# A change to a kernel

A Trainium2 kernel in Tile for eight cores. Each change is traced through the code before it is run; then its result is given, and at the end why.

## The inputs

From the reference program:

~~~python
kernel_name = 'mk_metaformer_d1_conv_nchw768_r4_2f63f2'
_drawn_inputs = setup_float32
def setup_float32(seed: int=0):
    np.random.seed(seed)
    _w = jnp.asarray
    def _rec_inputs():
        import jax
        import jax.numpy as jnp
        _gk = jax.random.key(0)
        x = -0.0002221 + 1 * jax.random.normal(jax.random.fold_in(_gk, 1), (8, 192, 16, 16), jnp.float32)
        return x
    x = _rec_inputs()
    def _L0_conv_setup():
        import jax, jax.numpy as jnp
        import numpy as np
        K = 7
        PAD = K // 2
        EPS = 1e-12
        def _offsets():
            offs = []
            offs += [(i, i) for i in range(K)]
            offs += [(i, K // 2) for i in range(K)]
            offs += [(i, K - 1 - i) for i in range(K)]
            offs += [(K // 2, i) for i in range(K)]
            return offs
        key = jax.random.key(0)
        k1, k2, k3 = jax.random.split(key, 3)
        B, C, H, W = (8, 192, 16, 16)
        OUT_C = 192
        feature = jax.random.normal(k1, (B, C, H, W), dtype=jnp.float32)
        conv_w = jax.random.normal(k2, (OUT_C, C + 4 * K), dtype=jnp.float32) * 0.02
        conv_b = jax.random.normal(k3, (OUT_C,), dtype=jnp.float32) * 0.02
        return {'feature': feature, 'conv_w': conv_w, 'conv_b': conv_b}
    _L0_conv_all = _L0_conv_setup()
    _L0_conv_in = {k: v for k, v in _L0_conv_all.items() if k in ('conv_w', 'conv_b')}
    del _L0_conv_all
    def _L0_ffn_setup():
        import jax, jax.numpy as jnp
        import numpy as np
        E = 8
        TOP_K = 2
        CAP_RATIO = 1.2
        key = jax.random.key(0)
        k1, k2, k3, k4 = jax.random.split(key, 4)
        B, L, D, H = (2, 512, 192, 512)
        x = jax.random.normal(k1, (B, L, D), dtype=jnp.float32)
        Wg = jax.random.normal(k2, (D, E), dtype=jnp.float32) * 0.02
        W1 = jax.random.normal(k3, (E, D, 2 * H), dtype=jnp.float32) * 0.02
        W2 = jax.random.normal(k4, (E, H, D), dtype=jnp.float32) * 0.02
        return {'x': x, 'Wg': Wg, 'W1': W1, 'W2': W2}
    _L0_ffn_all = _L0_ffn_setup()
    _L0_ffn_in = {k: v for k, v in _L0_ffn_all.items() if k in ('Wg', 'W1', 'W2')}
    del _L0_ffn_all
    return {'x': x, 'L0_conv_conv_w': _L0_conv_in['conv_w'], 'L0_conv_conv_b': _L0_conv_in['conv_b'], 'L0_ffn_Wg': _L0_ffn_in['Wg'], 'L0_ffn_W1': _L0_ffn_in['W1'], 'L0_ffn_W2': _L0_ffn_in['W2']}
def setup_float32(seed=0):
    import zlib
    import numpy as np
    out = dict(_drawn_inputs(seed))
    spreads = {}
    factors = {'L0_conv_conv_b': 2.894, 'L0_ffn_Wg': 5.361, 'L0_ffn_W1': 4.639, 'L0_ffn_W2': 4.642}
    for name, (base, spread) in spreads.items():
        noise = np.random.default_rng([zlib.crc32(name.encode()), seed]).standard_normal(out[name].shape)
        drawn = base * np.exp(spread * noise) if base else spread * noise
        out[name] = jnp.asarray(drawn.astype(out[name].dtype))
    for name, factor in factors.items():
        out[name] = (out[name] * factor).astype(out[name].dtype)
    return out
def setup_inputs():
    return {k: jnp.asarray(v).astype(jnp.bfloat16) for k, v in setup_float32(0).items()}
~~~

## The kernel

This version passes the check below.

~~~python
import numpy as np
import concourse.bass as bass
from concourse import mybir
from concourse.libnrt import PhysicalAddress, get_dma_mask_from_physical, logical_to_physical_core_id
F32 = mybir.dt.float32
BF16 = mybir.dt.bfloat16
U32 = mybir.dt.uint32
ALU = mybir.AluOpType
ACTF = mybir.ActivationFunctionType
POOL = mybir.EngineType.Pool
SP = mybir.EngineType.SP
ORDERED = {mybir.EngineType.PE, mybir.EngineType.DVE, mybir.EngineType.Activation, POOL}
B, C, HW = 8, 192, 256
E, H = 8, 512
CAP = 307
PAD = 52
S = 96
ND = 2
GROUPS = [list(range(8))]
def input_shard_spec():
    return {"x": (("core_a", "core_b", "hbm"), None, None, None)}
def offsets():
    K = 7
    o = [(i, i) for i in range(K)] + [(i, 3) for i in range(K)]
    o += [(i, K - 1 - i) for i in range(K)] + [(3, i) for i in range(K)]
    return [(r - 3, c - 3) for r, c in o]
def valid_table():
    t = np.zeros((128, 2, 28), np.float32)
    for blk in range(2):
        for p in range(128):
            h, w = divmod(blk * 128 + p, 16)
            for k, (dr, dc) in enumerate(offsets()):
                t[p, blk, k] = 0 <= h + dr < 16 and 0 <= w + dc < 16
    return t.reshape(128, 56)
def kernel(tc, ins, outs):
    nc = tc.nc
    x, out = ins["x"], outs[0]
    cw_d, cb_d = ins["L0_conv_conv_w"], ins["L0_conv_conv_b"]
    wg_d, w1_d, w2_d = ins["L0_ffn_Wg"], ins["L0_ffn_W1"], ins["L0_ffn_W2"]
    vt_d = nc.inline_tensor(valid_table(), name="valid_tab")
    with (
        tc.sbuf_pool(name="c", bufs=1) as cp,
        tc.sbuf_pool(name="wk", bufs=3) as wk,
        tc.psum_pool(name="ps", bufs=1) as ps,
        tc.manual_schedule(engines=ORDERED),
    ):
        def bank(i, shape, dtype, name):
            return ps.tile(shape, dtype, name=name, tag=f"b{i}")
        xc = cp.tile([96, 2, 256], BF16, name="xc")
        nc.sync.dma_start(xc[:], x[0].rearrange("(j p) h w -> p j (h w)", p=96))
        cw = cp.tile([96, 2, 220], BF16, name="cw")
        nc.scalar.dma_start(cw[:], cw_d.rearrange("(j p) c -> p j c", p=96))
        wcT = cp.tile([29, 192], BF16, name="wcT")
        nc.sync.dma_start(wcT[28:29, :], cb_d.rearrange("(a c) -> a c", a=1))
        vt = cp.tile([128, 2, 28], F32, name="vt")
        nc.sync.dma_start(vt[:], vt_d[:, :].rearrange("p (b k) -> p b k", b=2))
        w1, w2 = [], []
        def load_expert(e):
            a = cp.tile([128, 3, 512], BF16, name=f"w1_{e}")
            for hlf in range(2):
                nc.sync.dma_start(a[64 * hlf:64 * hlf + 64],
                                  w1_d[e, :, 512 * hlf:512 * hlf + 512].rearrange("(j p) f -> p j f", p=64))
            b = cp.tile([128, 4, 192], BF16, name=f"w2_{e}")
            nc.sync.dma_start(b[:], w2_d[e].rearrange("(p b) d -> p b d", b=4))
            w1.append(a)
            w2.append(b)
        wg = cp.tile([128, 2, 8], BF16, name="wg")
        load_expert(0)
        for e in range(1, E):
            load_expert(e)
            if e == 1:
                nc.sync.dma_start(wg[:, 0, :], wg_d[0:128, :])
                nc.sync.dma_start(wg[0:64, 1, :], wg_d[128:192, :])
        spin = cp.tile([1, 1], F32, name="spin")
        nc.vector.memset(spin[:], 0.0)
        nc.scalar.activation(spin[:], spin[:], ACTF.Silu)
        shift = cp.tile([128, 384], BF16, name="shift")
        nc.vector.memset(shift[:], 1.0)
        nc.gpsimd.affine_select(shift[:], shift[:], [[-1, 384]], ALU.is_equal, 0.0, base=128, channel_multiplier=1)
        ident = shift[:, 128:256]
        prods = cp.tile([96, 13, 2, PAD + 256], BF16, name="prods")
        nc.vector.memset(prods[:, :, :, 0:PAD], 0.0)
        neg1 = cp.tile([96, 96], BF16, name="neg1")
        nc.vector.memset(neg1[:], -1.0)
        cen = cp.tile([96, 96], BF16, name="cen")
        nc.vector.tensor_scalar(cen[:], ident[:96, :96], 192.0, -1.0, op0=ALU.mult, op1=ALU.add)
        ones = cp.tile([128, 256], BF16, name="ones")
        nc.vector.memset(ones[:], 1.0)
        mh = cp.tile([128, 4], F32, name="mh")
        nc.vector.memset(mh[:], -0.5)
        corrT = [cp.tile([29, 128], BF16, name=f"corrT{b}") for b in range(2)]
        for b in range(2):
            nc.vector.memset(corrT[b][:], 1.0)
        nc.gpsimd.memset(prods[:, :, :, PAD + 204:PAD + 256], 0.0)
        lo = cp.tile([128, 2, 256], BF16, name="lo")
        nc.gpsimd.memset(lo[:, :, 192:256], 0.0)
        iota8 = cp.tile([128, 8], F32, name="iota8")
        nc.gpsimd.iota(iota8[:], [[1, 8]], base=0, channel_multiplier=0, allow_small_or_imprecise_dtypes=True)
        def spin_pe(n, i):
            idle = bank(i, [128, 256], F32, "idle")
            for _ in range(n):
                nc.tensor.matmul(idle[:], ones[:, 0:128], ones[:], start=True, stop=True)
        cps = [bank(i, [96, 256], F32, f"cps{i}") for i in range(2)]
        for j in range(2):
            for i in range(2):
                nc.tensor.matmul(cps[j][:], (cen if i == j else neg1)[:], xc[:, i, :], start=(i == 0), stop=(i == 1))
        cc_ = cp.tile([96, 2, 256], BF16, name="cc_")
        nc.scalar.mul(cc_[:, 0, :], cps[0][:], 1.0 / 192)
        nc.vector.tensor_scalar(cc_[:, 1, :], cps[1][:], 1.0 / 192, None, op0=ALU.mult)
        for j in range(2):
            nc.scalar.activation(prods[:, 12, j, PAD:PAD + 256], cps[j][:], ACTF.Square, scale=1.0 / 192)
        WT = cp.tile([96, 2, 192], BF16, name="WT")
        wps = bank(3, [96, 2, 192], BF16, "wps")
        for oj in range(2):
            for j in range(2):
                nc.tensor.transpose(wps[:, j, 96 * oj:96 * oj + 96], cw[:, oj, 96 * j:96 * j + 96], ident[:96, :96])
        nc.scalar.copy(WT[:], wps[:])
        wcps = bank(4, [28, 192], BF16, "wcps")
        for oj in range(2):
            nc.tensor.transpose(wcps[:, 96 * oj:96 * oj + 96], cw[:, oj, 192:220], ident[:96, :96])
        X = [bank(i, [128, 192], F32, f"X{i}") for i in (2, 6)]
        for blk in range(2):
            for j in range(2):
                nc.tensor.matmul(X[blk][:, 96 * j:96 * j + 96], xc[:, j, 128 * blk:128 * blk + 128], ident[:96, :96],
                                 start=(j == 0), stop=True, skip_group_check=True)
        R0 = bank(5, [128, 4], F32, "R0")
        def window(k, n0, j):
            return prods[:, k, j, PAD + n0:PAD + n0 + 128]
        for blk in range(2):
            for j in range(2):
                nc.tensor.matmul(R0[:, 2 + blk:3 + blk], xc[:, j, 128 * blk:128 * blk + 128], ones[:96, 0:1],
                                 start=(j == 0), stop=(j == 1))
        for blk in range(2):
            for j in range(2):
                nc.tensor.matmul(R0[:, blk:blk + 1], window(12, 128 * blk, j), ones[:96, 0:1],
                                 start=(j == 0), stop=(j == 1))
        offs = offsets()
        flat = [dr * 16 + dc for dr, dc in offs]
        half = [(o, s) for o, s in enumerate(flat) if s > 0]
        index = {dd: o for o, dd in enumerate(offs)}
        pooled = [2, 5]
        def product(k):
            o, s = half[k]
            eng = nc.gpsimd if k in pooled else nc.vector
            eng.tensor_tensor(prods[:, k, :, PAD:PAD + 256 - s], cc_[:, :, 0:256 - s], cc_[:, :, s:256], ALU.mult)
        corr = [bank(1, [128, 28], F32, "corr0"), bank(5, [128, 28], F32, "corr1")]
        def product_sums(k, blk):
            o, s = half[k]
            neg = index[(-offs[o][0], -offs[o][1])]
            for col, n0 in ((o, 128 * blk), (neg, 128 * blk - s)):
                for j in range(2):
                    nc.tensor.matmul(corr[blk][:, col:col + 1], window(k, n0, j), ones[:96, 0:1],
                                     start=(j == 0), stop=(j == 1))
        def centre_sums(blk):
            for j in range(2):
                nc.tensor.matmul(corr[blk][:, 3:28:7], window(12, 128 * blk, j), ones[:96, 0:4],
                                 start=(j == 0), stop=(j == 1))
        order = [k for k in range(12) if k not in pooled]
        product(pooled[0])
        for k in order[:4]:
            product(k)
        pw = cp.tile([128, 2, 2], F32, name="pw")
        rq = cp.tile([128, 2, 2], F32, name="rq")
        nc.vector.tensor_scalar(pw[:, 0, :], R0[:, 0:2], 1.0 / 192, 1e-6, op0=ALU.mult, op1=ALU.add)
        nc.vector.tensor_copy(pw[:, 1, :], R0[:, 0:2])
        nc.gpsimd.tensor_tensor(rq[:].rearrange("p a b -> p (a b)"), pw[:].rearrange("p a b -> p (a b)"), mh[:],
                                ALU.pow)
        nm = cp.tile([128, 2], F32, name="nm")
        nc.vector.tensor_scalar(nm[:], R0[:, 2:4], -1.0 / 192, None, op0=ALU.mult)
        product(pooled[1])
        for k in order[4:8]:
            product(k)
        r = rq[:, 0, :]
        q = cp.tile([128, 2, 1], F32, name="q")
        qb = cp.tile([128, 2], BF16, name="qb")
        nrm = cp.tile([128, 2], F32, name="nrm")
        qv = cp.tile([128, 2, 28], F32, name="qv")
        nc.vector.scalar_tensor_tensor(q[:, :, 0], r, 1e12, rq[:, 1, :], ALU.mult, ALU.min)
        nc.vector.tensor_tensor(nrm[:], r, nm[:], ALU.mult)
        nc.vector.tensor_copy(qb[:], q[:, :, 0])
        product(order[8])
        nc.vector.tensor_tensor(qv[:], vt[:], q[:].to_broadcast([128, 2, 28]), ALU.mult)
        product(order[9])
        wsp = bank(3, [128, 192], F32, "wsp")
        for j in range(2):
            nc.tensor.matmul(wsp[:], ones[:96, 0:128], WT[:, j, :], start=(j == 0), stop=(j == 1))
        WX = bank(0, [128, 2, 192], F32, "WX")
        for blk in range(2):
            for j in range(2):
                nc.tensor.matmul(WX[:, blk, :], xc[:, j, 128 * blk:128 * blk + 128], WT[:, j, :],
                                 start=(j == 0), stop=(j == 1))
        centre_sums(0)
        for k in order[:5] + pooled[:1]:
            product_sums(k, 0)
        centre_sums(1)
        for k in order[:3]:
            product_sums(k, 1)
        ws = cp.tile([128, 192], F32, name="ws")
        nc.scalar.copy(ws[:], wsp[:])
        nc.scalar.copy(wcT[0:28, :], wcps[:])
        rwx = [cp.tile([128, 192], F32, name=f"rwx{b}") for b in range(2)]
        rws = [cp.tile([128, 192], F32, name=f"rws{b}") for b in range(2)]
        for blk in range(2):
            nc.scalar.mul(rwx[blk][:], WX[:, blk, :], rq[:, 0, blk:blk + 1])
            nc.scalar.mul(rws[blk][:], ws[:], nrm[:, blk:blk + 1])
            nc.gpsimd.tensor_tensor(rwx[blk][:], rwx[blk][:], rws[blk][:], ALU.add)
        for k in order[5:8]:
            product_sums(k, 0)
        qh = cp.tile([128, 2, 28], F32, name="qh")
        def shifted_q(blk, i):
            qs = bank(i, [128, 28], F32, "qs")
            for o, s in enumerate(flat):
                cross = s > 0 if blk == 0 else s < 0
                near = 128 + s
                far = s if blk == 0 else 256 + s
                nc.tensor.matmul(qs[:, o:o + 1], shift[:, near:near + 128], qb[:, blk:blk + 1], start=True,
                                 stop=not cross, skip_group_check=True)
                if cross:
                    nc.tensor.matmul(qs[:, o:o + 1], shift[:, far:far + 128], qb[:, 1 - blk:2 - blk], start=False,
                                     stop=True, skip_group_check=True)
            nc.vector.tensor_tensor(qh[:, blk, :], qs[:], qv[:, blk, :], ALU.mult)
        shifted_q(0, 7)
        for k in order[8:] + pooled[1:]:
            product_sums(k, 0)
        acc = cp.tile([128, 2, 192], F32, name="acc")
        st = cp.tile([128, 2, 6], F32, name="st")
        mv = cp.tile([128, 2, 2], F32, name="mv")
        r2 = [cp.tile([128, 1], F32, name=f"r2{b}") for b in range(2)]
        nmr = cp.tile([128, 2, 1], F32, name="nmr")
        xln = cp.tile([128, 2, 192], F32, name="xln")
        hh = [cp.tile([128, 256], BF16, name=f"hh{b}") for b in range(2)]
        xT = cp.tile([128, 3, 256], BF16, name="xT")
        lT = cp.tile([128, 2, 256], BF16, name="lT")
        corrm = [cp.tile([128, 28], BF16, name=f"corrm{b}") for b in range(2)]
        def corr_scale(blk):
            nc.vector.tensor_tensor(corrm[blk][:], corr[blk][:], qh[:, blk, :], ALU.mult)
        def corr_turn(blk):
            cT = bank(4 - blk, [28, 128], BF16, "cT")
            nc.tensor.transpose(cT[:], corrm[blk][:], ident)
            nc.scalar.copy(corrT[blk][0:28, :], cT[:])
        def corr_conv(blk):
            nc.tensor.matmul(X[blk][:], corrT[blk][:], wcT[:], start=False, stop=True, skip_group_check=True)
        def y_sum(blk):
            nc.vector.tensor_tensor(acc[:, blk, :], X[blk][:], rwx[blk][:], ALU.add)
        def y_stats(blk):
            nc.vector.bn_stats(st[:, blk, :], acc[:, blk, :])
            y_var(blk)
        def y_var(blk):
            nc.vector.bn_aggr(mv[:, blk, :], st[:, blk, :])
            nc.vector.tensor_scalar(r2[blk][:], mv[:, blk, 1:2], 1e-5, None, op0=ALU.add)
            nc.gpsimd.tensor_tensor(r2[blk][:], r2[blk][:], mh[:, 0:1], ALU.pow)
        def normalize(blk):
            for cols, src in ((slice(0, 192), slice(0, 192)), (slice(192, 256), slice(0, 64))):
                nc.vector.tensor_scalar(hh[blk][:, cols], acc[:, blk, src], mv[:, blk, 0:1], r2[blk][:],
                                        op0=ALU.subtract, op1=ALU.mult)
        def to_channels(blk, i):
            xTp = bank(i, [128, 3, 128], BF16, "xTp")
            for j in range(3):
                nc.tensor.transpose(xTp[:, j, :], hh[blk][:, 64 * j:64 * j + 128], ident)
            nc.vector.tensor_copy(xT[:, :, 128 * blk:128 * blk + 128], xTp[:])
        def low_parts(blk):
            nc.vector.scalar_tensor_tensor(nmr[:, blk, :], mv[:, blk, 0:1], -1.0, r2[blk][:], ALU.mult, ALU.mult)
            nc.scalar.activation(xln[:, blk, :], acc[:, blk, :], ACTF.Identity, bias=nmr[:, blk, :],
                                 scale=r2[blk][:])
            nc.gpsimd.tensor_tensor(lo[:, blk, 0:192], xln[:, blk, :], hh[blk][:, 0:192], ALU.subtract)
        def low_to_channels(blk):
            lTp = bank(5 + blk, [128, 2, 128], BF16, "lTp")
            for j in range(2):
                nc.tensor.transpose(lTp[:, j, :], lo[:, blk, 128 * j:128 * j + 128], ident)
            nc.scalar.copy(lT[:, :, 128 * blk:128 * blk + 128], lTp[:])
        nc.gpsimd.memset(wg[64:128, 1, :], 0.0)
        below = cp.tile([8, 8], BF16, name="below")
        nc.gpsimd.memset(below[:], 2.0)
        nc.gpsimd.affine_select(below[:], below[:], [[1, 8]], ALU.is_gt, 0.0, base=0, channel_multiplier=-1)
        tri = cp.tile([128, 128], BF16, name="tri")
        nc.gpsimd.memset(tri[:], 2.0)
        nc.gpsimd.affine_select(tri[:], tri[:], [[1, 128]], ALU.is_ge, 0.0, base=0, channel_multiplier=-1)
        nc.gpsimd.affine_select(tri[:], tri[:], [[1, 128]], ALU.not_equal, 1.0, base=0, channel_multiplier=-1)
        twos = cp.tile([128, 128], BF16, name="twos")
        nc.gpsimd.memset(twos[:], 2.0)
        slots = cp.tile([128, S], BF16, name="slots")
        nc.gpsimd.iota(slots[:], [[2, S]], base=1, channel_multiplier=0, allow_small_or_imprecise_dtypes=True)
        pid = nc.gpsimd.partition_id()
        lower = cp.tile([8, 1, 128], BF16, name="lower")
        nc.gpsimd.tensor_copy(lower[:], below[:, bass.ds(pid, 1)].unsqueeze(2).to_broadcast([8, 1, 128]))
        lgs = cp.tile([128, 2, 8], F32, name="lgs")
        mx = cp.tile([128, 2, 8], F32, name="mx")
        mi = cp.tile([128, 2, 8], U32, name="mi")
        mif = cp.tile([128, 2, 2, 1], F32, name="mif")
        oh = cp.tile([128, 4, 8], BF16, name="oh")
        ohv = oh[:].rearrange("p (b k) e -> p b (k e)", b=2)
        mine = cp.tile([1, 16], BF16, name="mine")
        every = cp.tile([8, 16], BF16, name="every")
        ohw = cp.tile([128, 4, 8], F32, name="ohw")
        wt = cp.tile([128, 2, 8], F32, name="wt")
        def logits():
            lg = bank(7, [128, 2, 8], F32, "lg")
            for blk in range(2):
                cols = slice(128 * blk, 128 * blk + 128)
                for j in range(2):
                    nc.tensor.matmul(lg[:, blk, :], xT[:, 2 * j, cols], wg[:, j, :], start=(j == 0), stop=False)
                for j in range(2):
                    nc.tensor.matmul(lg[:, blk, :], lT[:, j, cols], wg[:, j, :], start=False, stop=(j == 1))
            return lg
        def route(lg):
            nc.vector.tensor_copy(lgs[:], lg[:])
            for blk in range(2):
                nc.vector.max(mx[:, blk, :], lgs[:, blk, :])
            for blk in range(2):
                nc.vector.max_index(mi[:, blk, :], mx[:, blk, :], lgs[:, blk, :])
            nc.vector.tensor_copy(mif[:].rearrange("p b k o -> p b (k o)"), mi[:, :, 0:2])
            nc.vector.tensor_tensor(oh[:], iota8[:].unsqueeze(1).to_broadcast([128, 4, 8]),
                                    mif[:].rearrange("p b k o -> p (b k) o").to_broadcast([128, 4, 8]), ALU.is_equal)
        def counts():
            cntp = bank(7, [1, 16], F32, "cntp")
            for blk in range(2):
                nc.tensor.matmul(cntp[:], ones[:, 0:1], ohv[:, blk, :], start=(blk == 0), stop=(blk == 1))
            nc.scalar.copy(mine[:], cntp[:])
            with tc.collective(replica_groups=GROUPS, shared_outs=[every[:]], sems=1, stream="cnt") as cc:
                (recv,) = cc.sems
                inc = cc.remote_dma_broadcast_einops(every[:], mine[:], remote_sem=recv, repeat="R p f -> S (R p) f")
                cc.wait_inc(recv, inc, acquire=[every[:]])
        def route_weights():
            dd = cp.tile([128, 2, 1], F32, name="dd")
            nc.gpsimd.tensor_tensor(dd[:], mx[:, :, 0:1], mx[:, :, 1:2], ALU.subtract)
            th = cp.tile([128, 2, 1], F32, name="th")
            nc.scalar.activation(th[:], dd[:], ACTF.Tanh, scale=0.5)
            w12 = cp.tile([128, 2, 2, 1], F32, name="w12")
            nc.gpsimd.tensor_scalar(w12[:, :, 0, :], th[:], 0.5, 0.5, op0=ALU.mult, op1=ALU.add)
            nc.gpsimd.tensor_scalar(w12[:, :, 1, :], th[:], -0.5, 0.5, op0=ALU.mult, op1=ALU.add)
            nc.gpsimd.tensor_tensor(ohw[:], oh[:], w12[:].rearrange("p b k o -> p (b k) o").to_broadcast([128, 4, 8]),
                                    ALU.mult)
        rank = cp.tile([128, 2, 16], F32, name="rank")
        ranks = cp.tile([128, 2, 8], F32, name="ranks")
        wtb = cp.tile([128, 2, 8], BF16, name="wtb")
        flag = cp.tile([1, 1], U32, name="flag")
        def rank_tokens():
            rk = bank(7, [128, 2, 16], F32, "rk")
            for blk in range(2):
                nc.tensor.matmul(rk[:, blk, :], tri[:], ohv[:, blk, :], start=True, stop=(blk == 0))
                if blk:
                    nc.tensor.matmul(rk[:, blk, :], twos[:], ohv[:, 0, :], start=False, stop=True)
            nc.vector.tensor_copy(rank[:], rk[:])
            nc.vector.tensor_tensor(ranks[:], rank[:, :, 0:8], rank[:, :, 8:16], ALU.add)
        def overflow_flag():
            n8 = cp.tile([1, 8], F32, name="n8")
            top = cp.tile([1, 8], F32, name="top")
            nc.vector.tensor_tensor(n8[:], mine[:, 0:8], mine[:, 8:16], ALU.add)
            nc.vector.max(top[:], n8[:])
            nc.vector.tensor_copy(flag[:], top[:, 0:1])
        def capacity():
            low = bank(7, [128, 16], F32, "low")
            nc.tensor.matmul(low[:], lower[:, 0, :], every[:], start=True, stop=True)
            pos = cp.tile([128, 2, 16], F32, name="pos")
            nc.vector.tensor_tensor(pos[:], rank[:], low[:].unsqueeze(1).to_broadcast([128, 2, 16]), ALU.add)
            kw = cp.tile([128, 2, 16], F32, name="kw")
            nc.vector.scalar_tensor_tensor(kw[:], pos[:], float(2 * CAP - 1),
                                           ohw[:].rearrange("p (b k) e -> p b (k e)", b=2), ALU.is_le, ALU.mult)
            nc.vector.tensor_tensor(wt[:], kw[:, :, 0:8], kw[:, :, 8:16], ALU.add)
            nc.vector.tensor_copy(wtb[:], wt[:])
        fin = cp.tile([128, 2, 192], BF16, name="fin")
        oT = cp.tile([96, 2, 256], BF16, name="oT")
        land = cp.tile([96, 8, 2, 256], BF16, name="land")
        acts, ups = {}, {}
        def up_mm(e, parts, rhs, n, banks):
            ups[e] = []
            for (h0, h1), (gi, ui) in zip(parts, banks):
                g = bank(gi, [128, h1 - h0, n], F32, "g")
                u = bank(ui, [128, h1 - h0, n], F32, "u")
                ups[e].append((h0, h1, g, u))
                for hb in range(h0, h1):
                    for j in range(3):
                        for hlf, dst in ((1, u), (0, g)):
                            pp = slice(64 * hlf, 64 * hlf + 64)
                            nc.tensor.matmul(dst[:, hb - h0, :], w1[e % E][pp, (j + hlf) % 3, hb:512:4], rhs(pp, j),
                                             start=(j == 0), stop=(j == 2), tile_position=(64 * hlf, 0))
            acts[e] = wk.tile([128, 4, n], BF16, name="act", tag=f"act{n}", bufs=4)
        def silu(e):
            for i, (h0, h1, g, u) in enumerate(ups[e]):
                n = u.shape[2]
                sg = wk.tile([128, h1 - h0, n], BF16, name="sg", tag=f"sg{n}", bufs=4)
                nc.scalar.activation(sg[:], u[:], ACTF.Silu)
                ups[e][i] = (h0, h1, g, sg)
        def mult(e):
            for h0, h1, g, sg in ups.pop(e):
                nc.vector.tensor_tensor(acts[e][:, h0:h1, :], g[:], sg[:], ALU.mult)
        def up_all(d, gi, ui):
            cols = slice(128 * (d // E), 128 * (d // E) + 128)
            up_mm(d, [(0, 4)], lambda pp, j: xT[pp, j, cols], 128, [(gi, ui)])
        def down_all(d, y):
            for hb in range(4):
                nc.tensor.matmul(y, acts[d][:, hb, :], w2[d % E][:, hb, :], start=(hb == 0), stop=(hb == 3))
        pick = [cp.tile([128, 2, S], BF16, name=f"pick{e}") for e in range(E)]
        xg, put, outp = {}, {}, []
        def pick_slots(e):
            for blk in range(2):
                nc.vector.tensor_scalar(pick[e][:, blk, :], slots[:], ranks[:, blk, e:e + 1], None, op0=ALU.is_equal)
        def gather(e):
            xp = bank(2, [128, 3, S], F32, "xp")
            for j in range(3):
                for blk in range(2):
                    nc.tensor.matmul(xp[:, j, :], hh[blk][:, 64 * j:64 * j + 128], pick[e][:, blk, :],
                                     start=(blk == 0), stop=(blk == 1))
            pp = bank(7, [S, 2, 128], BF16, "pp")
            for blk in range(2):
                nc.tensor.transpose(pp[:, blk, :], pick[e][:, blk, :], ident)
            xg[e] = wk.tile([128, 3, S], BF16, name="xg", tag="xg", bufs=3)
            nc.vector.tensor_copy(xg[e][:], xp[:])
            put[e] = wk.tile([S, 2, 128], BF16, name="put", tag="put", bufs=4)
            nc.scalar.copy(put[e][:], pp[:])
        def up(e, parts=1):
            i = e % 2
            if parts == 1:
                up_mm(e, [(0, 4)], lambda pp, j: xg[e][pp, j, :], S, [(i, 3 + i)])
            else:
                up_mm(e, [(0, 2), (2, 4)], lambda pp, j: xg[e][pp, j, :], S, [(i, 3 + i), (1 - i, 4 - i)])
        yps, yss = {}, {}
        def down(e, half=None):
            d0, d1 = (0, 192) if half is None else (96 * half, 96 * half + 96)
            if not half:
                yss[e] = wk.tile([S, 192], BF16, name="ys", tag="ys", bufs=3)
                ws = wk.tile([S, 1], F32, name="ws", tag="ws", bufs=3)
                yps[e] = ws
            y = bank(5, [S, 256], F32, "y")
            if not half:
                for blk in range(2):
                    nc.tensor.matmul(y[:, 200:201], pick[e][:, blk, :], wtb[:, blk, e:e + 1],
                                     start=(blk == 0), stop=(blk == 1))
            for hb in range(4):
                nc.tensor.matmul(y[:, 0:d1 - d0], acts[e][:, hb, :], w2[e][:, hb, d0:d1],
                                 start=(hb == 0), stop=(hb == 3))
            if not half:
                nc.scalar.copy(yps[e][:], y[:, 200:201])
            nc.scalar.mul(yss[e][:, d0:d1], y[:, 0:d1 - d0], yps[e][:])
        def scatter(e, half=None):
            d = slice(0, 192) if half is None else slice(96 * half, 96 * half + 96)
            if not outp:
                outp.append(bank(6, [128, 2, 192], F32, "outp"))
            for blk in range(2):
                nc.tensor.matmul(outp[0][:, blk, d], put[e][:, blk, :], yss[e][:, d],
                                 start=(e == ND and blk == 0), stop=(e == E - 1), skip_group_check=True)
        ov = out.rearrange("b (j p) h w -> p b j (h w)", p=96)
        def finish(j, i):
            d = slice(96 * j, 96 * j + 96)
            nc.vector.tensor_tensor(fin[:, :, d], outp[0][:, :, d], acc[:, :, d], ALU.add)
            oTp = bank(i, [96, 2, 128], BF16, "oTp")
            for blk in range(2):
                nc.tensor.transpose(oTp[:, blk, :], fin[:, blk, d], ident)
            nc.scalar.copy(oT[:, j, :], oTp[:].rearrange("p b n -> p (b n)"))
        def give():
            with tc.collective(replica_groups=GROUPS, shared_outs=[land[:]], sems=2, stream="out") as cc:
                for arm in tc.SwitchCoreId([POOL, SP], n=128):
                    rank_ = arm.logical % 8
                    root = logical_to_physical_core_id(arm.logical - rank_, arm.node_id_4)
                    pa = PhysicalAddress.from_phys(root, node_id=arm.node_id_4)
                    mask = get_dma_mask_from_physical(arm.pa.phys, root)
                    if rank_:
                        for j in range(2):
                            cc.remote_dma(land[:, rank_, j, :], oT[:, j, :], remote_sem=cc.sems[j], pid=pa.pnc,
                                          routing_id=pa.rid, dma_engine_mask=mask)
                    else:
                        cc.wait_entry_barrier(synchronizes=[land[:]])
                        n = sum(get_dma_mask_from_physical(
                            logical_to_physical_core_id(arm.logical + k, arm.node_id_4), root).bit_count()
                            for k in range(1, 8))
                        for j in range(2):
                            nc.sync.dma_start(ov[:, 0, j, :], oT[:, j, :])
                            cc.wait_inc(cc.sems[j], n, acquire=[land[:, :, j, :]])
                            nc.sync.dma_start(ov[:, 1:8, j, :], land[:, 1:8, j, :])
        corr_scale(0)
        for k in order[3:6] + pooled[:1]:
            product_sums(k, 1)
        corr_turn(0)
        shifted_q(1, 3)
        corr_conv(0)
        y_sum(0)
        for k in order[6:] + pooled[1:]:
            product_sums(k, 1)
        corr_scale(1)
        spin_pe(2, 7)
        y_stats(0)
        corr_turn(1)
        spin_pe(2, 7)
        corr_conv(1)
        spin_pe(3, 7)
        normalize(0)
        y_sum(1)
        nc.vector.bn_stats(st[:, 1, :], acc[:, 1, :])
        to_channels(0, 7)
        spin_pe(3, 4)
        y_var(1)
        low_parts(0)
        up_all(0, 0, 3)
        silu(0)
        normalize(1)
        to_channels(1, 7)
        low_to_channels(0)
        up_all(1, 1, 4)
        low_parts(1)
        mult(0)
        silu(1)
        up_all(8, 2, 3)
        mult(1)
        low_to_channels(1)
        silu(8)
        lg = logits()
        up_all(9, 0, 4)
        route(lg)
        mult(8)
        silu(9)
        counts()
        rank_tokens()
        route_weights()
        mult(9)
        pick_slots(2)
        pick_slots(3)
        yd = cp.tile([128, 4, 192], F32, name="yd")
        for i, d in enumerate((0, 1, 8, 9)):
            y = bank(5 + i % 2, [128, 192], F32, "yd")
            down_all(d, y[:])
            nc.scalar.copy(yd[:, i, :], y[:])
        gather(2)
        gather(3)
        pick_slots(4)
        up(2)
        silu(2)
        mult(2)
        gather(4)
        pick_slots(5)
        up(3)
        silu(3)
        overflow_flag()
        capacity()
        mult(3)
        tmp = cp.tile([128, 192], F32, name="tmp")
        for i, d in enumerate((0, 1, 8, 9)):
            nc.gpsimd.tensor_scalar(tmp[:], yd[:, i, :], wt[:, d // E, d % E:d % E + 1], None, op0=ALU.mult)
            nc.gpsimd.tensor_tensor(acc[:, d // E, :], acc[:, d // E, :], tmp[:], ALU.add)
        for e in range(4, E - 1):
            down(e - 2)
            if e + 1 < E:
                gather(e + 1)
            if e > 4:
                scatter(e - 3)
            if e + 2 < E:
                pick_slots(e + 2)
            up(e)
            silu(e)
            mult(e)
        more = nc.values_load(flag[0:1, 0:1], engines=[mybir.EngineType.PE, mybir.EngineType.DVE,
                                                       mybir.EngineType.Activation], min_val=0, max_val=256)
        down(E - 3)
        scatter(E - 4)
        up(E - 1, parts=2)
        with tc.If(more > S):
            wo = cp.tile([128, 2, 8], F32, name="wo")
            nc.vector.scalar_tensor_tensor(wo[:], ranks[:], float(2 * S), wt[:], ALU.is_gt, ALU.mult)
            for blk in range(2):
                for e in range(ND, E):
                    pass
        silu(E - 1)
        mult(E - 1)
        down(E - 2)
        scatter(E - 3)
        down(E - 1, 0)
        down(E - 1, 1)
        scatter(E - 2)
        scatter(E - 1, 0)
        finish(0, 3)
        scatter(E - 1, 1)
        finish(1, 4)
        give()
~~~

## The check

Each version is built for the chip and then run in the instruction-level simulator with its race detector on. The run must end, and the outputs must be finite and agree with the reference within bounds. A version can fail by a data race, a semaphore race, a deadlock, NaN or inf, wrong values, a read of memory that it has not written, or a refusal by the build. The simulator fills memory that was never written with NaN and refuses most reads of bytes that still belong to an earlier tile. Tile gives a tile its slot at its first write; tiles of one tag take their slots in the order in which the code first writes them, while other ready work may be reordered; a deadlock over slots is found when the kernel is built.

## Change 1, to the kernel above

~~~diff
--- before.py
+++ after.py
@@ -10,6 +10,7 @@
 POOL = mybir.EngineType.Pool
 SP = mybir.EngineType.SP
 ORDERED = {mybir.EngineType.PE, mybir.EngineType.DVE, mybir.EngineType.Activation, POOL}
+BRANCH = {mybir.EngineType.PE, mybir.EngineType.DVE, mybir.EngineType.Activation}
 B, C, HW = 8, 192, 256
 E, H = 8, 512
 CAP = 307
@@ -250,6 +251,7 @@
             nc.vector.tensor_scalar(r2[blk][:], mv[:, blk, 1:2], 1e-5, None, op0=ALU.add)
             nc.gpsimd.tensor_tensor(r2[blk][:], r2[blk][:], mh[:, 0:1], ALU.pow)
         def normalize(blk):
+            nc.vector.scalar_tensor_tensor(nmr[:, blk, :], mv[:, blk, 0:1], -1.0, r2[blk][:], ALU.mult, ALU.mult)
             for cols, src in ((slice(0, 192), slice(0, 192)), (slice(192, 256), slice(0, 64))):
                 nc.vector.tensor_scalar(hh[blk][:, cols], acc[:, blk, src], mv[:, blk, 0:1], r2[blk][:],
                                         op0=ALU.subtract, op1=ALU.mult)
@@ -259,7 +261,6 @@
                 nc.tensor.transpose(xTp[:, j, :], hh[blk][:, 64 * j:64 * j + 128], ident)
             nc.vector.tensor_copy(xT[:, :, 128 * blk:128 * blk + 128], xTp[:])
         def low_parts(blk):
-            nc.vector.scalar_tensor_tensor(nmr[:, blk, :], mv[:, blk, 0:1], -1.0, r2[blk][:], ALU.mult, ALU.mult)
             nc.scalar.activation(xln[:, blk, :], acc[:, blk, :], ACTF.Identity, bias=nmr[:, blk, :],
                                  scale=r2[blk][:])
             nc.gpsimd.tensor_tensor(lo[:, blk, 0:192], xln[:, blk, :], hh[blk][:, 0:192], ALU.subtract)
@@ -358,7 +359,6 @@
                                            ohw[:].rearrange("p (b k) e -> p b (k e)", b=2), ALU.is_le, ALU.mult)
             nc.vector.tensor_tensor(wt[:], kw[:, :, 0:8], kw[:, :, 8:16], ALU.add)
             nc.vector.tensor_copy(wtb[:], wt[:])
-        fin = cp.tile([128, 2, 192], BF16, name="fin")
         oT = cp.tile([96, 2, 256], BF16, name="oT")
         land = cp.tile([96, 8, 2, 256], BF16, name="land")
         acts, ups = {}, {}
@@ -385,7 +385,7 @@
             for h0, h1, g, sg in ups.pop(e):
                 nc.vector.tensor_tensor(acts[e][:, h0:h1, :], g[:], sg[:], ALU.mult)
         def up_all(d, gi, ui):
-            cols = slice(128 * (d // E), 128 * (d // E) + 128)
+            cols = slice(128 * (d // E % 2), 128 * (d // E % 2) + 128)
             up_mm(d, [(0, 4)], lambda pp, j: xT[pp, j, cols], 128, [(gi, ui)])
         def down_all(d, y):
             for hb in range(4):
@@ -404,9 +404,9 @@
             pp = bank(7, [S, 2, 128], BF16, "pp")
             for blk in range(2):
                 nc.tensor.transpose(pp[:, blk, :], pick[e][:, blk, :], ident)
-            xg[e] = wk.tile([128, 3, S], BF16, name="xg", tag="xg", bufs=3)
+            xg[e] = wk.tile([128, 3, S], BF16, name="xg", tag="xg", bufs=4)
             nc.vector.tensor_copy(xg[e][:], xp[:])
-            put[e] = wk.tile([S, 2, 128], BF16, name="put", tag="put", bufs=4)
+            put[e] = wk.tile([S, 2, 128], BF16, name="put", tag="put", bufs=6)
             nc.scalar.copy(put[e][:], pp[:])
         def up(e, parts=1):
             i = e % 2
@@ -414,39 +414,35 @@
                 up_mm(e, [(0, 4)], lambda pp, j: xg[e][pp, j, :], S, [(i, 3 + i)])
             else:
                 up_mm(e, [(0, 2), (2, 4)], lambda pp, j: xg[e][pp, j, :], S, [(i, 3 + i), (1 - i, 4 - i)])
-        yps, yss = {}, {}
-        def down(e, half=None):
-            d0, d1 = (0, 192) if half is None else (96 * half, 96 * half + 96)
-            if not half:
-                yss[e] = wk.tile([S, 192], BF16, name="ys", tag="ys", bufs=3)
-                ws = wk.tile([S, 1], F32, name="ws", tag="ws", bufs=3)
-                yps[e] = ws
-            y = bank(5, [S, 256], F32, "y")
-            if not half:
+        yss = {}
+        def down(e, i=5):
+            y = bank(i, [S, 256], F32, "y")
+            for hb in range(4):
+                nc.tensor.matmul(y[:, 0:192], acts[e][:, hb, :], w2[e][:, hb, :], start=(hb == 0), stop=(hb == 3))
+            yss[e] = wk.tile([S, 192], BF16, name="ys", tag="ys", bufs=4)
+            nc.scalar.mul(yss[e][:], y[:, 0:192], wslot[:, e:e + 1])
+        wslot = cp.tile([S, E], F32, name="wslot")
+        def slot_weights(e0, e1):
+            wp = bank(7, [S, E], F32, "wp")
+            for e in range(e0, e1):
                 for blk in range(2):
-                    nc.tensor.matmul(y[:, 200:201], pick[e][:, blk, :], wtb[:, blk, e:e + 1],
+                    nc.tensor.matmul(wp[:, e:e + 1], pick[e][:, blk, :], wtb[:, blk, e:e + 1],
                                      start=(blk == 0), stop=(blk == 1))
-            for hb in range(4):
-                nc.tensor.matmul(y[:, 0:d1 - d0], acts[e][:, hb, :], w2[e][:, hb, d0:d1],
-                                 start=(hb == 0), stop=(hb == 3))
-            if not half:
-                nc.scalar.copy(yps[e][:], y[:, 200:201])
-            nc.scalar.mul(yss[e][:, d0:d1], y[:, 0:d1 - d0], yps[e][:])
-        def scatter(e, half=None):
-            d = slice(0, 192) if half is None else slice(96 * half, 96 * half + 96)
+            nc.scalar.copy(wslot[:, e0:e1], wp[:, e0:e1])
+        def scatter(e):
             if not outp:
-                outp.append(bank(6, [128, 2, 192], F32, "outp"))
-            for blk in range(2):
-                nc.tensor.matmul(outp[0][:, blk, d], put[e][:, blk, :], yss[e][:, d],
-                                 start=(e == ND and blk == 0), stop=(e == E - 1), skip_group_check=True)
+                outp.append(bank(6, [96, 2, 256], F32, "outp"))
+            for j in range(2):
+                nc.tensor.matmul(outp[0][:, j, :], yss[e][:, 96 * j:96 * j + 96],
+                                 put[e][:].rearrange("s b n -> s (b n)"), start=(e == ND and j == 0),
+                                 stop=(e == E - 1), skip_group_check=True)
+        accb = cp.tile([128, 2, 192], BF16, name="accb")
+        def scatter_acc():
+            for j in range(2):
+                for blk in range(2):
+                    nc.tensor.matmul(outp[0][:, j, 128 * blk:128 * blk + 128], accb[:, blk, 96 * j:96 * j + 96], ident,
+                                     start=False, stop=False, skip_group_check=True)
         ov = out.rearrange("b (j p) h w -> p b j (h w)", p=96)
-        def finish(j, i):
-            d = slice(96 * j, 96 * j + 96)
-            nc.vector.tensor_tensor(fin[:, :, d], outp[0][:, :, d], acc[:, :, d], ALU.add)
-            oTp = bank(i, [96, 2, 128], BF16, "oTp")
-            for blk in range(2):
-                nc.tensor.transpose(oTp[:, blk, :], fin[:, blk, d], ident)
-            nc.scalar.copy(oT[:, j, :], oTp[:].rearrange("p b n -> p (b n)"))
         def give():
             with tc.collective(replica_groups=GROUPS, shared_outs=[land[:]], sems=2, stream="out") as cc:
                 for arm in tc.SwitchCoreId([POOL, SP], n=128):
@@ -490,83 +486,97 @@
         spin_pe(3, 4)
         y_var(1)
         low_parts(0)
+        dense = [e + E * blk for blk in range(2) for e in range(ND)]
         up_all(0, 0, 3)
+        normalize(1)
+        low_parts(1)
         silu(0)
-        normalize(1)
         to_channels(1, 7)
         low_to_channels(0)
         up_all(1, 1, 4)
-        low_parts(1)
         mult(0)
+        low_to_channels(1)
         silu(1)
         up_all(8, 2, 3)
+        lg = logits()
+        route(lg)
+        up_all(9, 0, 4)
+        silu(8)
         mult(1)
-        low_to_channels(1)
-        silu(8)
-        lg = logits()
-        up_all(9, 0, 4)
-        route(lg)
-        mult(8)
-        silu(9)
         counts()
         rank_tokens()
+        silu(9)
+        pick_slots(2)
+        mult(8)
         route_weights()
+        yd = cp.tile([128, 4, 192], F32, name="yd")
+        def dense_down(i):
+            y = bank(5 + i % 2, [128, 192], F32, "yd")
+            down_all(dense[i], y[:])
+            nc.scalar.copy(yd[:, i, :], y[:])
+        dense_down(0)
+        dense_down(1)
+        gather(2)
         mult(9)
-        pick_slots(2)
         pick_slots(3)
-        yd = cp.tile([128, 4, 192], F32, name="yd")
-        for i, d in enumerate((0, 1, 8, 9)):
-            y = bank(5 + i % 2, [128, 192], F32, "yd")
-            down_all(d, y[:])
-            nc.scalar.copy(yd[:, i, :], y[:])
-        gather(2)
+        dense_down(2)
+        dense_down(3)
         gather(3)
         pick_slots(4)
         up(2)
         silu(2)
+        gather(4)
         mult(2)
-        gather(4)
+        capacity()
         pick_slots(5)
         up(3)
         silu(3)
-        overflow_flag()
-        capacity()
         mult(3)
         tmp = cp.tile([128, 192], F32, name="tmp")
-        for i, d in enumerate((0, 1, 8, 9)):
+        for i, d in enumerate(dense):
             nc.gpsimd.tensor_scalar(tmp[:], yd[:, i, :], wt[:, d // E, d % E:d % E + 1], None, op0=ALU.mult)
             nc.gpsimd.tensor_tensor(acc[:, d // E, :], acc[:, d // E, :], tmp[:], ALU.add)
         for e in range(4, E - 1):
+            if e == 4:
+                slot_weights(2, 5)
             down(e - 2)
-            if e + 1 < E:
-                gather(e + 1)
+            gather(e + 1)
+            slot_weights(e + 1, e + 2)
             if e > 4:
                 scatter(e - 3)
             if e + 2 < E:
                 pick_slots(e + 2)
+            if e == 5:
+                overflow_flag()
             up(e)
             silu(e)
             mult(e)
-        more = nc.values_load(flag[0:1, 0:1], engines=[mybir.EngineType.PE, mybir.EngineType.DVE,
-                                                       mybir.EngineType.Activation], min_val=0, max_val=256)
+        more = nc.values_load(flag[0:1, 0:1], engines=sorted(BRANCH, key=str), min_val=0, max_val=256)
         down(E - 3)
         scatter(E - 4)
         up(E - 1, parts=2)
+        down(E - 2)
+        scatter(E - 3)
+        silu(E - 1)
+        mult(E - 1)
         with tc.If(more > S):
             wo = cp.tile([128, 2, 8], F32, name="wo")
             nc.vector.scalar_tensor_tensor(wo[:], ranks[:], float(2 * S), wt[:], ALU.is_gt, ALU.mult)
             for blk in range(2):
                 for e in range(ND, E):
-                    pass
-        silu(E - 1)
-        mult(E - 1)
-        down(E - 2)
-        scatter(E - 3)
-        down(E - 1, 0)
-        down(E - 1, 1)
+                    d = 2 * E + E * blk + e
+                    up_all(d, 0, 3)
+                    silu(d)
+                    mult(d)
+                    y = bank(2, [128, 192], F32, "yo")
+                    down_all(d, y[:])
+                    nc.vector.scalar_tensor_tensor(acc[:, blk, :], y[:], wo[:, blk, e:e + 1], acc[:, blk, :],
+                                                   ALU.mult, ALU.add)
+        nc.scalar.copy(accb[:], acc[:])
+        down(E - 1, 2)
+        scatter_acc()
         scatter(E - 2)
-        scatter(E - 1, 0)
-        finish(0, 3)
-        scatter(E - 1, 1)
-        finish(1, 4)
+        scatter(E - 1)
+        nc.scalar.copy(oT[:, 0, :], outp[0][:, 0, :])
+        nc.vector.tensor_copy(oT[:, 1, :], outp[0][:, 1, :])
         give()
~~~

### Trace

1. Hunks in order.
 - `BRANCH`: a set of three engines.
 - The `nmr` line moves from `low_parts` to `normalize`.
 - `fin` is removed.
 - `up_all` columns use `d // E % 2`.
 - `xg` bufs go 3 to 4, `put` bufs 4 to 6.
 - `down` loses halves and the weight column; it gains a bank argument, and `ys` has 4 bufs.
 - New `wslot` and `slot_weights` use bank 7.
 - `scatter` writes a transposed `outp` [96, 2, 256] in bank 6.
 - New `accb` and `scatter_acc`; `finish` is removed.
 - The main sequence is reordered, the If gets a body on banks 0, 3 and 2, and two engines evacuate `outp`.

2. `nmr`. Does any reader precede its writer? `normalize(0)` comes after `y_stats(0)`, which calls `y_var(0)` and so issues `mv` and `r2`. `normalize(1)` comes after `y_var(1)`. The reader, `bias=nmr[:, blk, :]`, is in `low_parts(0)` and `low_parts(1)`, each later than its `normalize`. Closed by that order.

3. Front reorder, as slots under in-order queues. Here the last reader of each bank is written before the next writer.
 - Bank 0: `WX` is read by the `rwx` multiplies, then `up_all(0, 0, 3)`; g0 is read by `mult(0)`, written before `up_all(9, 0, 4)`.
 - Bank 3: cT(1) copied, u0 read by `silu(0)`, then `up_all(8, 2, 3)`.
 - Bank 4: idle, u1 read by `silu(1)`, then u9.
 - Bank 2: X[0] is read by `y_sum(0)`, then g8.
 - Banks 5 and 6: `lTp` follows `corr1` (read by `corr_scale(1)`) and X[1] (read by `y_sum(1)`).
 - Bank 7: xTp(0), xTp(1), lg, cntp, rk, each copied out before the next.

4. Is there a cross-queue cycle here? ACT runs both `low_parts`, `silu(0)`, two lT copies, `silu(1)`. `low_parts(1)` wants DVE's `normalize(1)`, which wants only `acc` and `y_var(1)`. PE's lTp(1) wants Pool's `lo`, which wants hh1 and xln1, both earlier. DVE's `mult(0)` wants `silu(0)`. `logits` wants both lT halves, whose copies are written before it. `route(lg)` follows `logits`. No arrow points forward in the code, so no cycle.

5. Routing section. `rank_tokens` produces `ranks` before `pick_slots(2)`. `mult(8)` reads g8 in bank 2 before `gather(2)` writes xp there. `dense = [0, 1, 8, 9]`; `dense_down(0)` and `(1)` need `mult(0)` and `mult(1)`, both earlier. `dense_down(2)` takes acts[8] after `mult(8)`, and `(3)` takes acts[9] after `mult(9)`. Banks 5, 6, 5, 6 are each copied by ACT in between. The tag act128 has 4 bufs for exactly these four. `yd` order matches `enumerate(dense)` in the Pool accumulation.

6. `capacity` now precedes `up(3)`. Its inputs are `rank`, `ohw`, `every` and `lower`; `route_weights` and the `acquire=[every[:]]` wait are earlier. Bank 7 held pp of `gather(4)`, copied to put[4] by ACT inside that call. Closed.

7. Loop trips.
 - e=4: `slot_weights(2, 5)` reads pick 2, 3, 4 and `wtb`, all written. Bank 7 held `low`, already read into `pos`. Each column is a start/stop pair closed before the next column starts; PSUM clearing touches bits, not data, as the Trainium skill's "PSUM — Partial Sum Buffer" page states, so finished columns stay. `down(2)` scales by wslot[:, 2:3], written. `gather(5)` uses pick[5]; `slot_weights(5, 6)` follows with wp after pp is copied. `up(4)` takes banks 0 and 3 after `mult(2)` and `silu(2)`.
 - e=5: `down(3)`, `gather(6)`, column 6, `scatter(2)` opening bank 6 after the last yd copy, `pick_slots(7)`, `overflow_flag` with `mine` long written, `up(5)` on banks 1 and 4.
 - e=6: `down(4)`, `gather(7)`, column 7, `scatter(3)`, `up(6)`.
 
 Every `down` from 2 to 7 thus has its column; `wslot` is a closure name bound before the first call.

8. Pools. `put` has tiles 2 to 7: six in six slots. `ys`: yss[6] needs yss[2], released by `scatter(2)`; yss[7] needs yss[3], released by `scatter(3)`. xg[6] needs xg[2], released by `up(2)`; xg[7] needs xg[3], released by `up(3)`. acts[6] and acts[7] in act96 need `down(2)` and `down(3)`, both earlier. Space growth is about 1.5 KiB against a small footprint.

9. `scatter` shapes. lhsT is yss [96, 96], rhs is put [96, 256], output [96, 256] fp32, 1 KiB per j, so `outp` is exactly one 2 KiB bank. Does j=1 without start add onto stale data? The j=0 start of e=2 clears bits over the whole bank for quadrants 0 to 2, which the 96 partitions cover, so j=1 overwrites. Later j=0 matmuls find their own bits set and add. The value is sum over s of ys[s, d]·put[s, n], the channel-major result.

10. `scatter_acc`. out[:, j, 128·blk…] adds accb[:, blk, 96j…]ᵀ times identity: [96, 128], bits set already, so it accumulates. `accb` is written by ACT after the If and after Pool's last `acc` add. Cost: `acc` is rounded to bf16 before the sum, and the output is rounded again. That adds about half a bf16 step, where `fin` rounded once. Small, though the bound is not printed.

11. The If. d = 16 + 8·blk + e, so `d // E % 2` is blk and `d % E` is e: right columns and weights. Banks 0 and 3 held parts of expert 7, read by `silu(E - 1)` and `mult(E - 1)`, now written before the If. Bank 2's xp(7) was copied. Within it each trip's g, u and y are consumed before the next. All its engines (PE, ACT, DVE) are in `BRANCH`, which load the register; Pool is not used inside. `scalar_tensor_tensor` has one PSUM tensor input. With 64 assignments per expert on average and the limit at 96, the branch is probably not taken; the earlier empty body passed.

12. Tail. `down(E - 1, 2)` uses bank 2 after yo. Then `scatter(6)`, `scatter(7)`. ACT reads `outp[0][:, 0, :]` and DVE `outp[0][:, 1, :]`: same bank, same quadrants. Does that collide? The Trainium skill's PSUM page says two engines on one bank × quadrant collide, reads against reads included. Both name one tile, and Tile serializes any same-bank pair of two engines within a tensor, so the DVE copy waits. `oT` keeps channel 96j + p, as `give` expects; both halves are written before it.

13. Weighing. No slot cycle, no unwritten read and no illegal operand turned up. The riskiest new access is the paired bank-6 evacuation, closed by same-tensor bank serialization; next is the bf16 rounding of `acc`, then the filled If body. The forecast is a pass.

Verdict before the run: it passes the check (chance of passing: 86 in 100).

### Result

The version passed the check.

## Why change 1 passed

A near version deadlocked:

~~~text
concourse.bass_interp.DeadlockException: Deadlock detected!
Tile wp_967 (needed by I-968, InstMatmult from kernel.py::429) is waiting for a slot of tag 'b7' of pool 'ps' (bufs=1); all of that tag's slots are held by pp_960.
Tile put_965 (needed by I-966, InstTensorCopy from kernel.py::410) is waiting for a slot of tag 'put' (without tag= or offset=, a tile's tag is its name) of pool 'wk' (bufs=4); all of that tag's slots are held by put_755, put_784, put_829, put_908.
If the tiles on a line above must be live at the same time, raise bufs= for their tag or give some of them another tag.
[cut]
~~~

From that version to this one:

~~~diff
--- before.py
+++ after.py
@@ -405,7 +405,7 @@
             for blk in range(2):
                 nc.tensor.transpose(pp[:, blk, :], pick[e][:, blk, :], ident)
-            xg[e] = wk.tile([128, 3, S], BF16, name="xg", tag="xg", bufs=3)
+            xg[e] = wk.tile([128, 3, S], BF16, name="xg", tag="xg", bufs=4)
             nc.vector.tensor_copy(xg[e][:], xp[:])
-            put[e] = wk.tile([S, 2, 128], BF16, name="put", tag="put", bufs=4)
+            put[e] = wk.tile([S, 2, 128], BF16, name="put", tag="put", bufs=6)
             nc.scalar.copy(put[e][:], pp[:])
         def up(e, parts=1):
@@ -420,5 +420,5 @@
             for hb in range(4):
                 nc.tensor.matmul(y[:, 0:192], acts[e][:, hb, :], w2[e][:, hb, :], start=(hb == 0), stop=(hb == 3))
-            yss[e] = wk.tile([S, 192], BF16, name="ys", tag="ys", bufs=3)
+            yss[e] = wk.tile([S, 192], BF16, name="ys", tag="ys", bufs=4)
             nc.scalar.mul(yss[e][:], y[:, 0:192], wslot[:, e:e + 1])
         wslot = cp.tile([S, E], F32, name="wslot")
~~~

The place most easily broken is trip e = 5 of the expert loop. `gather(6)` writes `put[6]`, then `slot_weights(6, 7)` writes `wp` into bank 7, and only then does `scatter(2)` read `put[2]` for the last time. All PE work keeps code order, since PE is in `ORDERED`.

With `bufs=4`, `put[2]` to `put[5]` hold every slot, so the ACT copy into `put[6]` waits for `scatter(2)`. That copy is the last reader of `pp`, so `pp` keeps bank 7. The `wp` matmul waits for bank 7, and `scatter(2)` stands behind it on PE. The near version's message shows this cycle: `wp_967` waits for 'b7' held by `pp_960`, and `put_965` waits for a slot held by `put_755, put_784, put_829, put_908`.

`bufs=6` gives all six tiles a slot, so the copy never waits for a slot. The deciding rule, that a tile waits for its slot at its first write, comes from the check's text and the message.

The kernel before the change also had four `put` slots. No `slot_weights` stood between `gather(e + 1)` and `scatter(e - 3)` there, so PE reached the scatter.

By count, three `xg` slots and three `ys` slots would not close a cycle (not run).

On a chip. No chip run of this version is shown, and a pass in the simulator leaves that open.

The trace in hindsight. Step 8 decided it with "six in six slots"; step 7 has the matching order, `wp` after `pp` is copied. Neither joins them into the cycle that fewer slots would close.

False in step 5: "for exactly these four". The If body writes 2 × 6 = 12 more `act128` tiles, reusing the slots after the dense tiles are read.

False in step 8: "about 1.5 KiB". Extra `xg` is 576 bytes, `put` 1024, `ys` 384 and `wslot` 32; `accb` and `fin` cancel at 768, and `ws` frees 12, giving 2004 unpadded.

Step 11's "probably not taken" is a guess that a pass does not settle. Loose in step 11: "the earlier empty body". That If already held the `wo` instruction; only its loops were empty. The pass settles step 10's rounding doubt within the check; for the bank-6 pair it shows only that the check raised nothing.

To carry over. When a change puts a PE write to a reused PSUM bank between a gather and the scatter that frees a pool slot, count the live tiles of that slot's tag at that point. With PE in `ORDERED`, the bank's evacuation must not need a slot that only the later scatter frees.
